# A change to a kernel

A Trainium2 kernel in raw Bass. Each change is traced through the code before it is run; then its result is given, and at the end why.

## The inputs

From the reference program:

~~~python
kernel_name = 'mk_prb_d2_jaxref_r8_8cc7d2'
~~~

The reference program's inputs, by name, type and shape:

~~~text
L0_attn_x: float32 [8, 512, 128]
L0_attn_W_qkv: float32 [128, 384]
L0_attn_b_qkv: float32 [384]
L0_ffn_sW1: float32 [1, 128, 512]
L0_ffn_sb1: float32 [1, 512]
L0_ffn_sW2: float32 [1, 512, 128]
L0_ffn_sb2: float32 [1, 128]
L0_ffn_rW1: float32 [15, 128, 256]
L0_ffn_rb1: float32 [15, 256]
L0_ffn_rW2: float32 [15, 256, 128]
L0_ffn_rb2: float32 [15, 128]
L0_ffn_gW: float32 [128, 15]
L0_ffn_gb: float32 [15]
L1_attn_norm_w: float32 [128]
L1_attn_norm_b: float32 [128]
L1_attn_in_proj_w: float32 [128, 512]
L1_attn_conv_w: float32 [256, 4]
L1_attn_conv_b: float32 [256]
L1_attn_x_proj_w: float32 [256, 160]
L1_attn_dt_proj_w: float32 [128, 256]
L1_attn_dt_proj_b: float32 [256]
L1_attn_A_log: float32 [256, 16]
L1_attn_D_param: float32 [256]
L1_attn_out_proj_w: float32 [256, 128]
L1_ffn_w_router: float32 [16, 128]
L1_ffn_gate_up_proj: float32 [16, 128, 512]
L1_ffn_down_proj: float32 [16, 256, 128]
L1_ffn_w_gate: float32 [256, 128]
L1_ffn_w_up: float32 [256, 128]
L1_ffn_w_down: float32 [128, 256]
~~~

## The kernel

This version passes the check below. Parts that the changes do not touch are left out, as marked.

~~~python
import concourse.bass as bass
from concourse import mybir
from contextlib import ExitStack, contextmanager
F32 = mybir.dt.float32
BF16 = mybir.dt.bfloat16
I32 = mybir.dt.int32
ALU = mybir.AluOpType
ACT = mybir.ActivationFunctionType
AX = mybir.AxisListType
P = 128
B, L, D = 8, 512, 128
T = L // P
NT = B * T
H, HD = 16, 8
LN_EPS = 1e-5
Q_ROWS = [0, 0, 0, 1, 1, 2]
K_ROWS = [0, 1, 2, 0, 1, 0]
SR = 96
MR = SR + 3
HH = H // 2
VW = 32
class Chain:
    def __init__(self, eng, sem, base=0):
        self.eng, self.sem, self.base, self.n = eng, sem, base, 0
# ... lines 25 to 35 left out
def gather_rows(nc, R, tag, slot, b, got, arrived, which):
    K = slot.shape[1]
    for r in which:
        t, k = divmod(r, K)
# ... lines 40 to 45 stand in the diff
            return own.enter_context(nc.sbuf_tensor(name, shape, dt))
        def ps(name, shape, dt=F32):
            return own.enter_context(nc.psum_tensor(name, shape, dt))
        def sem(name):
            return nc.alloc_semaphore(name)
        E = A["gW"].shape[1]
# ... lines 52 to 78 left out
        stacks_zero = sem("stacks_zero")
# ... lines 80 to 85 left out
        block = own.enter_context(nc.Block())
        @block.sync
        def _(sp):
# ... lines 89 to 97 left out
            def load_x(b, u, first):
                if not first:
                    sp.wait_ge(summed, b - 1)
                sp.dma_start(x_t[:, u], x_d[bass.ds(b, 1)].rearrange("o p t d -> (o p) t d")).then_inc(x_in[u], 16)
            def copy_xn(b, u):
                sp.wait_ge(xn_done, b + 1)
                sp.dma_start(R["xn"][:, bass.ds(b * T, T), :], xn_t[:, u]).then_inc(xn_out[u], 16)
                sp.wait_ge(T_kept, b + 1)
                sp.dma_start(R["xnT"][:, bass.ds(b * L, L)], xT_t[:, u]).then_inc(xT_out[u], 16)
            def store_qk(b, u):
                sp.wait_ge(part3, b + 1)
                for n, dst in ((0, R["q_dram"]), (1, R["k_dram"])):
                    sp.dma_start(dst[bass.ds(b, 1)].rearrange("o c p t -> (o p) c t"), qk_p[:, u, n]).then_inc(qk_out[u], 16)
# ... lines 111 to 117 left out
            with sp.Fori(1, B // 2 - 1) as i:
# ... lines 119 to 122 left out
            for b in (B - 2, B - 1):
                copy_xn(b, b % 2)
                store_qk(b - 1, 1 - b % 2)
# ... lines 126 to 131 stand in the diff
        def _(pool):
            ident = R["ident"]
            nc.gpsimd.memset(minus_half[:], -0.5).then_inc(half_set, 1)
            pool.wait_ge(half_set, 1)
            nc.gpsimd.memset(ident[:], 0.0).then_inc(ident_set, 1)
            pool.wait_ge(ident_set, 1)
            nc.gpsimd.affine_select(out=ident[:], in_=ident[:], compare_op=ALU.not_equal, fill=1.0, base=0,
                                    pattern=[[-1, P]], channel_multiplier=1).then_inc(ident_set, 1)
            for n, stacks in enumerate((R["qs"], R["ks"])):
                nc.gpsimd.memset(stacks[:].bitcast(F32), 0.0).then_inc(stacks_zero, 1)
            pool.wait_ge(weights_in, 16 * (4 + 2 * HD))
            for n in range(2):
                nc.gpsimd.tensor_copy(wqk[:, n].rearrange("k (c h) -> k c h", c=HD),
                                      wqkv[:, n * D:(n + 1) * D].rearrange("k (h c) -> k c h", c=HD)).then_inc(w_turned, 1)
            with pool.Fori(0, B // 2) as i:
                for u in range(2):
                    b = i * 2 + u
                    rows = bass.ds(b * T, T)
# ... lines 150 to 152 left out
                    nc.gpsimd.tensor_tensor(R["acc"][:, rows, :], x_t[:, u], xn_t[:, u], ALU.add).then_inc(summed, 1)
        @block.vector
        def _(dve):
            dve.wait_ge(weights_in, 16 * (4 + 2 * HD))
# ... lines 157 to 239 left out
                    last = nc.tensor.transpose(p_T[:, t * P:(t + 1) * P], xn_t[:, u, t], R["ident"][:])
# ... lines 241 to 258 left out
def attention(nc, ctx, A, R):
    with ExitStack() as own:
        def sb(name, shape, dt):
            return own.enter_context(nc.sbuf_tensor(name, shape, dt))
        def ps(name, shape, dt=F32):
            return own.enter_context(nc.psum_tensor(name, shape, dt))
        def sem(name):
            return nc.alloc_semaphore(name)
        qs, ks = R["qs"], R["ks"]
# ... lines 268 to 273 left out
        at = sb("at", [P, 2, H, T, HD], F32)
        att = sb("att", [P, 2, T, D], F32)
        nmax = sb("nmax", [P, T, H], F32)
        nres = sb("nres", [P, T, HH], F32)
        nmp = sb("nmp", [P, T, 3, HH], BF16)
        nmT = sb("nmT", [3 * HH, L], BF16)
        p_st = ps("p_st", [P, 2, 2, L])
        p_s = ps("p_s", [P, 2, L])
        p_o = ps("p_o", [P, L])
# ... lines 283 to 289 stand in the diff
        o_kept, to_done, at_done, added = sem("o_kept"), sem("to_done"), sem("at_done"), sem("added")
        at_out, at_in = sem("at_out"), sem("at_in")
# ... lines 292 to 294 left out
        nm_in = [sem(f"nm_in{h}") for h in range(2)]
        identb_set, scattered, loaded = sem("identb_set"), sem("scattered"), sem("aloaded")
# ... lines 297 to 328 stand in the diff
            for h in range(2):
                place_max(0, 0, h, 1 + h)
            sp.wait_ge(zeros_set, 1)
            for table in (R["atable"], R["btable"]):
                n = table.shape[0] // P
# ... lines 334 to 339 stand in the diff
                sp.wait_ge(at_done, b * 4 + 4)
                sp.dma_start(R["at_dram"][u].rearrange("(h p c) -> p h c", h=H, p=P),
                             at[:, u].rearrange("p h t c -> p h (t c)")).then_inc(at_out, 16)
                sp.wait_ge(at_out, b * 16 + 16)
                sp.dma_start(att[:, u], R["at_dram"][u].rearrange("(t p d) -> p t d", t=T, p=P)).then_inc(at_in, 16)
            def batch(b, u, first=False, maxima=True, stacks=True):
# ... lines 346 to 352 stand in the diff
            for u in range(2):
                batch(u, u, first=True)
            with sp.Fori(1, B // 2 - 1) as i:
# ... lines 356 to 359 left out
            sp.wait_ge(loaded, 16)
        @block.gpsimd
        def _(pool):
            nc.gpsimd.memset(ones[:], 1.0).then_inc(ones_set, 1)
            nc.gpsimd.memset(zeros[:], 0.0).then_inc(zeros_set, 1)
            nc.gpsimd.tensor_copy(R["identb"][:], R["ident"][:]).then_inc(identb_set, 1)
            nc.gpsimd.memset(va[:], 0.0).then_inc(va_zero, 1)
            pool.wait_ge(va_zero, 1)
            nc.gpsimd.memset(va[:, :, :, :, HD], 1.0).then_inc(va_zero, 1)
            def place_v(b, u):
                nc.gpsimd.tensor_copy(va[:, u, :, :, 0:HD],
                                      R["v"][:, bass.ds(b * T, T), :].rearrange("p t (h c) -> p t h c", c=HD)).then_inc(va_set, 1)
            def batch(b, u, more):
                rows = bass.ds(b * T, T)
                pool.wait_ge(at_in, b * 16 + 16)
                nc.gpsimd.tensor_tensor(R["acc"][:, rows, :], R["acc"][:, rows, :], att[:, u], ALU.add).then_inc(added, 1)
                if more:
                    place_v(b + 2, u)
# ... lines 378 to 393 left out
        def _(pe):
# ... lines 395 to 437 left out
                    last = nc.tensor.transpose(p_m[:, t * P:(t + 1) * P], os_t[:, t::T], R["ident"][:])
                last.then_inc(to_done, 1)
            def batch(b, u, i, first, more):
                for w in range(UNITS):
                    if w == 0:
                        pe.wait_ge(nm_in[0], b * 16 + 16)
                        pe.wait_ge(va_set, b + 1)
                        if more:
                            pe.wait_ge(stacked[1 - u][0], (i + u) * LOADS + LOADS)
                    if w == UNITS // 2:
                        if more:
                            pe.wait_ge(stacked[1 - u][1], (i + u) * LOADS + LOADS)
# ... lines 450 to 462 left out
                products(b, u, UNITS - 1, first)
                if more:
# ... lines 465 to 471 stand in the diff
                max_scores(0, 0, n, first=True)
# ... lines 473 to 478 stand in the diff
                for u in range(2):
                    batch(i * 2 + u, u, i, False, True)
# ... lines 481 to 483 left out
        def _(act):
            def batch(b, first):
                for w in range(UNITS):
                    for x in range(2):
                        act.wait_ge(st_done, b * (2 * UNITS) + 2 * w + x + 1)
                        if x == 0 and not (first and w < 2):
                            act.wait_ge(pv_done, b * UNITS + w - 1)
                        nc.scalar.activation(pr[:, w % 2, 2 * x:2 * x + 2], p_st[:, x], ACT.Exp).then_inc(exp_done, 1)
            batch(0, True)
            with act.Fori(1, B) as b:
                batch(b, False)
        @block.vector
        def _(dve):
# ... lines 497 to 502 left out
            def split_max(b, hf, steps):
                m, rest = nmax[:, :, hf * HH:(hf + 1) * HH], nres[:]
                part = [nmp[:, :, c] for c in range(3)]
                dve.wait_ge(max_done, b * SCORES + (hf + 1) * (SCORES // 2))
# ... lines 507 to 512 left out
                nc.vector.tensor_tensor(part[2], rest, part[1], ALU.subtract).then_inc(parts_done, 1)
# ... lines 514 to 577 left out
def route(nc, ctx, R, tag, w, E, K, TILES):
    gate, slot, chosen, owner = R[tag + "gate"], R[tag + "slot"], R[tag + "chosen"], R[tag + "owner"]
    with ExitStack() as own:
        def sb(name, shape, dt=F32):
            return own.enter_context(nc.sbuf_tensor(tag + name, shape, dt))
        def sem(name):
            return nc.alloc_semaphore(tag + name)
# ... lines 585 to 609 left out
        block = own.enter_context(nc.Block())
        @block.gpsimd
        def _(pool):
            exact = dict(allow_small_or_imprecise_dtypes=True)
            nc.gpsimd.iota(e_no[:], [[0, NT], [1, E]], base=0, channel_multiplier=0, **exact).then_inc(tables, 1)
            nc.gpsimd.memset(ones[:], 1.0).then_inc(tables, 1)
            nc.gpsimd.memset(reset[:], 1.0).then_inc(tables, 1)
            pool.wait_ge(tables, 3)
            nc.gpsimd.memset(reset[:, :, 0], 0.0).then_inc(tables, 1)
            nc.gpsimd.affine_select(out=below[:], in_=ones[:], compare_op=ALU.is_gt, fill=0.0, base=0,
                                    pattern=[[1, P]], channel_multiplier=-1).then_inc(tables, 1)
            nc.gpsimd.iota(t_rows[:], [[0, E], [P, NT]], base=0, channel_multiplier=0, **exact).then_inc(tables, 1)
            nc.gpsimd.iota(tile_no[:], [[1, TILES], [0, E]], base=0, channel_multiplier=0, **exact).then_inc(tables, 1)
        @block.tensor
        def _(pe):
            pe.wait_ge(tables, 7)
            pe.wait_ge(picked_set, 1)
            nc.tensor.matmul(p_rank[:], below[:], picked[:], start=True, stop=True)
            nc.tensor.matmul(p_total[:], ones[:], picked[:], start=True, stop=True).then_inc(counted, 1)
# ... lines 629 to 670 left out
def softmax_weights(nc, ctx, R, E):
    with ExitStack() as own:
        def sem(name):
            return nc.alloc_semaphore(name)
        top = own.enter_context(nc.sbuf_tensor("r_top", [P, 3, NT], F32))
        logits, weights = R["logits"], R["weights"]
        chain, shifted, expd = sem("r_chain"), sem("r_shifted"), sem("r_expd")
        block = own.enter_context(nc.Block())
# ... lines 679 to 681 left out
        def _(dve):
            steps = Chain(dve, chain)
            steps.add(nc.vector.tensor_reduce(top[:, 0], logits[:], AX.X, ALU.max))
            steps.settle()
            nc.vector.tensor_tensor(weights[:], logits[:], by_row(top[:, 0]), ALU.subtract).then_inc(shifted, 1)
            dve.wait_ge(expd, 1)
            steps.add(nc.vector.tensor_reduce(top[:, 1], weights[:], AX.X, ALU.add))
            steps.settle()
            steps.add(nc.vector.reciprocal(top[:, 2], top[:, 1]))
            steps.settle()
            nc.vector.tensor_tensor(weights[:], weights[:], by_row(top[:, 2]), ALU.mult)
        @block.scalar
        def _(act):
            act.wait_ge(shifted, 1)
            nc.scalar.activation(weights[:], weights[:], ACT.Exp).then_inc(expd, 1)
# ... lines 697 to 699 left out
PER_LOAD = 4
def load_first(sp, R, tag, w1_d, loaded):
    sp.dma_start(R[tag + "w1"][:], w1_d.rearrange("e p f -> p e f")).then_inc(loaded, 16)
def load_second(sp, R, tag, w2_d, loaded):
    E, C = w2_d.shape[0], w2_d.shape[1] // P
    starts = range(0, E, PER_LOAD)
    for lo in starts:
        hi = min(lo + PER_LOAD, E)
# ... lines 708 to 710 left out
def expert_tiles(nc, R, tag, TILES, E, table_in, table_out, gated):
# ... lines 712 to 714 left out
    CF = W2.shape[1] // E
    owner = R[tag + "owner"]
    GROUPS = TILES // GROUP
    with ExitStack() as own:
        def sb(name, shape, dt=F32):
            return own.enter_context(nc.sbuf_tensor(tag + name, shape, dt))
        def sem(name):
            return nc.alloc_semaphore(tag + name)
# ... lines 723 to 735 left out
        x_turned, x_kept, w1_kept, w2_kept, h_done, sil_done, hid_done, y_done, y_kept = (
# ... lines 737 to 739 left out
        block = own.enter_context(nc.Block())
        def all_groups(eng, group, lo=0, hi=GROUPS):
# ... lines 742 to 769 left out
        def _(pe):
# ... lines 771 to 775 left out
                    last = nc.tensor.transpose(p_x[:, n * P:(n + 1) * P], xs[:, u % 3, n], R["ident"][:])
                last.then_inc(x_turned, 1)
            def hidden(g, u, n, first):
                if n == 0:
                    pe.wait_ge(x_kept, g + 1)
                pe.wait_ge(w1_kept, g * GROUP + n + 1)
                if not (first and u == 0):
                    pe.wait_ge(hid_done, g * GROUP + n - GROUP + 1)
                for c in range(C1):
                    last = nc.tensor.matmul(p_h[n][:, c], w1[:, n, c * P:(c + 1) * P], xT[:, u % 2, n * P:(n + 1) * P],
                                            start=True, stop=True)
                last.then_inc(h_done, 1)
# ... lines 788 to 811 left out
        def _(act):
# ... lines 813 to 822 left out
            def group(g, u, i, first):
# ... lines 824 to 827 left out
                for n in range(GROUP):
# ... lines 829 to 833 left out
                    else:
# ... lines 835 to 837 left out
                        for c in range(CF):
                            last = nc.scalar.activation(hid[:, u % 2, n, c], p_h[n][:, c], ACT.Gelu,
                                                        bias=b1[:, u % 3, n, c:c + 1])
                        last.then_inc(hid_done, 1)
# ... lines 842 to 847 left out
        def _(dve):
            def copy_weights(g, u, n, e, first):
                if not (first and u == 0):
                    dve.wait_ge(h_done, g * GROUP + n - GROUP + 1)
                nc.vector.tensor_copy(w1[:, n], W1[:, bass.ds(e, 1), :]).then_inc(w1_kept, 1)
                if n == 0 and not (first and u < 3):
                    dve.wait_ge(y_done, g - 2)
                if not gated:
                    nc.vector.tensor_copy(b1[:, u % 3, n], R["b1T"][:, bass.ds(e * CF, CF)]).then_inc(w2_kept, 1)
                nc.vector.tensor_copy(w2[:, u % 3, n], W2[:, bass.ds(e * CF, CF), :]).then_inc(w2_kept, 1)
            def hide(g, u, n, first):
                dve.wait_ge(sil_done, g * GROUP + n + 1)
                if n == 0 and not (first and u < 2):
                    dve.wait_ge(y_done, g - 1)
                nc.vector.tensor_tensor(hid[:, u % 2, n], sil[:, n], p_h[n][:, CF:C1], ALU.mult).then_inc(hid_done, 1)
            def group(g, u, i, first):
                _, e = nc.values_load_multi_w_load_instructions(
                    owner[0:1, bass.ds(g * GROUP, GROUP)], engines=[dve.engine], min_val=0, max_val=E - 1)
                for n in range(GROUP):
                    if gated and not (first and u == 0):
                        hide(g - 1, (u - 1) % 6, n, first and u > 0)
                    copy_weights(g, u, n, e[n], first)
            all_groups(dve, group)
# ... lines 871 to 904 stand in the diff
    with ExitStack() as own:
        def sb(name, shape, dt=F32):
            return own.enter_context(nc.sbuf_tensor("s_" + name, shape, dt))
        def sem(name):
            return nc.alloc_semaphore("s_" + name)
        hs = sb("hs", [P, 2, CS, L])
        gs = sb("gs", [P, T, E + 1])
        gT = sb("gT", [E + 1, L])
        p_h = own.enter_context(nc.psum_tensor("s_p_h", [P, 4, L], F32))
        p_g = own.enter_context(nc.psum_tensor("s_p_g", [E + 1, L], F32))
# ... lines 915 to 921 stand in the diff
            loads = load_second(sp, R, "a", A["rW2"], loaded)
# ... lines 923 to 928 stand in the diff
                        pe.wait_ge(hs_done, b * CS + c + 1 - CS)
                    nc.tensor.matmul(p_h[:, c], R["sw1"][:, c * P:(c + 1) * P], R["xnT"][:, bass.ds(b * L, L)],
                                     start=True, stop=True).then_inc(h_done, 1)
                pe.wait_ge(gs_done, b + 1)
                for t in range(T):
                    last = nc.tensor.transpose(p_g[:, t * P:(t + 1) * P], gs[:, t], R["ident"][:])
                last.then_inc(g_turned, 1)
            def output(b, u, first):
                pe.wait_ge(hs_done, b * CS + CS)
                pe.wait_ge(g_kept, b + 1)
                if not first:
                    pe.wait_ge(o_added, b - 1)
                for t in range(T):
                    tok = slice(t * P, (t + 1) * P)
                    for c in range(CS):
                        nc.tensor.matmul(p_o[:, u, t], hs[:, u, c, tok], R["sw2"][:, c], start=c == 0, stop=False)
                    last = nc.tensor.matmul(p_o[:, u, t], gT[:, tok], R["b2"][:], start=False, stop=True)
                last.then_inc(o_done, 1)
            for u in range(2):
                hidden(u, u == 0)
                output(u, u, True)
            with pe.Fori(1, B // 2) as i:
                for u in range(2):
                    hidden(i * 2 + u, False)
# ... lines 953 to 958 stand in the diff
                    if c == 0 and not first:
                        act.wait_ge(o_done, b - 1)
                    nc.scalar.activation(hs[:, u, c], p_h[:, c], ACT.Gelu, bias=R["b1T"][:, S0 + c:S0 + c + 1]).then_inc(hs_done, 1)
            for u in range(2):
                batch(u, u, True)
            with act.Fori(1, B // 2) as i:
                for u in range(2):
# ... lines 966 to 971 stand in the diff
                nc.vector.tensor_copy(gs[:], R["gates"][:, bass.ds(b * T, T), :]).then_inc(gs_done, 1)
            def batch(b, u, first, more=True):
                dve.wait_ge(g_turned, b + 1)
                if not first:
                    dve.wait_ge(o_done, b)
                nc.vector.tensor_copy(gT[:], p_g[:]).then_inc(g_kept, 1)
                if more:
                    gates(b + 1, False)
                dve.wait_ge(o_done, b + 1)
                rows = R["acc"][:, bass.ds(b * T, T), :]
                nc.vector.tensor_tensor(rows, rows, p_o[:, u], ALU.add).then_inc(o_added, 1)
# ... lines 983 to 990 left out
def norm_chain(nc, dve, pool_wait, steps, src, xc, sq, stat, out, out_sem, rstd):
# ... lines 992 to 1003 left out
    nc.vector.tensor_scalar(stat[:, 1], stat[:, 2], 1.0 / D, LN_EPS, ALU.mult, ALU.add).then_inc(pool_wait, 1)
    rstd()
    nc.vector.tensor_tensor(out, xc, by_token(stat[:, 3]), ALU.mult).then_inc(out_sem, 1)
TAPS = 4
DI = 256
NC = DI // P
NS = 16
DR = 128
def norm_and_mix(nc, ctx, A, R):
    E = A["w_router"].shape[0]
    with ExitStack() as own:
        def sb(name, shape, dt=F32):
            return own.enter_context(nc.sbuf_tensor("m_" + name, shape, dt))
        def sem(name):
            return nc.alloc_semaphore("m_" + name)
# ... lines 1019 to 1042 left out
        w_in, r_turned, r_kept, wtap_set, set_up = sem("w_in"), sem("r_turned"), sem("r_kept"), sem("wtap_set"), sem("set_up")
# ... lines 1044 to 1047 left out
        block = own.enter_context(nc.Block())
# ... lines 1049 to 1072 left out
        def _(pool):
# ... lines 1074 to 1078 left out
            for b in range(B):
                u, rows = b % 2, slice(b * T, (b + 1) * T)
# ... lines 1081 to 1157 left out
            nc.tensor.transpose(p_g[:].rearrange("p t e -> p (t e)")[:, 0:E], rrows[:], R["ident"][0:E, 0:E]).then_inc(r_turned, 1)
# ... lines 1159 to 1166 left out
                    last = nc.tensor.transpose(p_T[:, 0, t * P:(t + 1) * P], xn_t[:, u, t], R["ident"][:])
# ... lines 1168 to 1172 left out
                    last = nc.tensor.transpose(p_T[:, 1, t * P:(t + 1) * P], h_t[:, u, t], R["ident"][:])
# ... lines 1174 to 1198 left out
        def _(act):
            act.wait_ge(w_in, LOADS)
            def batch(b, u, i, first):
# ... lines 1202 to 1210 left out
                for c in range(4):
                    act.wait_ge(c_done, b * 4 + c + 1)
                    if c < NC:
                        nc.scalar.activation(R["u"][:, c, bass.ds(b * L, L)], p_c[:, c], ACT.Silu, bias=convb[:, c:c + 1]).then_inc(c_kept, 1)
                    else:
                        nc.scalar.activation(R["g"][:, c - NC, bass.ds(b * L, L)], p_c[:, c], ACT.Silu).then_inc(c_kept, 1)
# ... lines 1217 to 1221 left out
def step_sizes(nc, ctx, A, R):
    with ExitStack() as own:
        def sb(name, shape, dt=F32):
            return own.enter_context(nc.sbuf_tensor("d_" + name, shape, dt))
        def sem(name):
            return nc.alloc_semaphore("d_" + name)
        BC = 2 * NS
# ... lines 1229 to 1231 left out
        dtb = sb("dtb", [P, NC])
        dr = sb("dr", [P, L])
        first = sb("first", [3 * BC, L], BF16)
# ... lines 1235 to 1237 left out
        z_pos = sb("z_pos", [P, NC, L])
        z_ln = sb("z_ln", [P, NC, L])
        p_dr = own.enter_context(nc.psum_tensor("d_p_dr", [P, L], F32))
        p_bc = own.enter_context(nc.psum_tensor("d_p_bc", [3 * BC, L], F32))
# ... lines 1242 to 1248 stand in the diff
        LOADS = 16 * (2 + NC)
        @block.sync
        def _(sp):
            sp.dma_start(xpw[:], A["x_proj_w"].rearrange("(c p) n -> p c n", p=P)).then_inc(w_in, 16)
            sp.dma_start(dtw[:], A["dt_proj_w"]).then_inc(w_in, 16)
            for c in range(NC):
                sp.dma_start(dtb[:, c:c + 1], A["dt_proj_b"][c * P:(c + 1) * P].unsqueeze(1)).then_inc(w_in, 16)
            sp.dma_start(R["opw"][:], A["out_proj_w"].rearrange("(c p) d -> p c d", p=P)).then_inc(later_in, 16)
            for c in range(NC):
                sp.dma_start(R["dpar"][:, c:c + 1], A["D_param"][c * P:(c + 1) * P].unsqueeze(1)).then_inc(later_in, 16)
            sp.wait_ge(later_in, 16 * (1 + NC))
        @block.gpsimd
        def _(pool):
            pool.wait_ge(w_in, LOADS)
            nc.gpsimd.tensor_copy(bcw[:], xpw[:, :, DR:].unsqueeze(2).to_broadcast([P, NC, 3, BC])).then_inc(bcw_set, 1)
            for b in range(2):
# ... lines 1265 to 1270 stand in the diff
                    gather_rows(nc, R, "b", R["bslot"], b + 2, got[:, b % 2], arrived[b % 2], range(T))
        @block.tensor
        def _(pe):
            pe.wait_ge(w_in, LOADS)
            pe.wait_ge(bcw_set, 1)
            def batch(b, is_first):
                tok = bass.ds(b * L, L)
                if not is_first:
# ... lines 1279 to 1282 left out
                if not is_first:
                    pe.wait_ge(split, b * 4)
                for c in range(NC):
                    last = nc.tensor.matmul(p_bc[:], bcw[:, c].rearrange("p r n -> p (r n)"), R["u"][:, c, tok],
                                            start=c == 0, stop=c == NC - 1)
# ... lines 1288 to 1294 stand in the diff
            batch(0, True)
            with pe.Fori(1, B) as b:
                batch(b, False)
        @block.scalar
        def _(act):
            def set_pick(r):
                part = slice(r * BC, (r + 1) * BC)
                nc.scalar.activation(R["pick"][part], R["ident"][part, part].unsqueeze(2).to_broadcast([BC, BC, P]), ACT.Copy)
            set_pick(0)
            act.wait_ge(w_in, LOADS)
            nc.scalar.activation(R["A_neg"][:], R["A_log"][:], ACT.Exp).then_inc(a_exp, 1)
            def batch(b, is_first):
                act.wait_ge(z_done, b + 1)
                if not is_first:
                    act.wait_ge(d_done, b)
# ... lines 1310 to 1319 stand in the diff
            batch(0, True)
            set_pick(1)
            batch(1, False)
            set_pick(2)
            with act.Fori(2, B) as b:
                batch(b, False)
        @block.vector
        def _(dve):
            dve.wait_ge(a_exp, 1)
            nc.vector.tensor_scalar(R["A_neg"][:], R["A_neg"][:], -1.0, None, ALU.mult)
            def batch(b, is_first):
                tok = bass.ds(b * L, L)
                dve.wait_ge(dr_done, b + 1)
                if not is_first:
                    dve.wait_ge(z_done, b)
                nc.vector.tensor_copy(dr[:], p_dr[:]).then_inc(dr_kept, 1)
                dve.wait_ge(bc_done, b + 1)
                nc.vector.tensor_copy(first[:], p_bc[:]).then_inc(split, 1)
                dve.wait_ge(split, b * 4 + 1)
                nc.vector.tensor_tensor(rest[:], p_bc[:], first[:], ALU.subtract).then_inc(split, 1)
                nc.vector.tensor_copy(R["bc"][0:BC, tok], first[0:BC])
                dve.wait_ge(split, b * 4 + 2)
                nc.vector.tensor_copy(first[BC:2 * BC], rest[BC:2 * BC])
                nc.vector.tensor_copy(first[2 * BC:], rest[2 * BC:]).then_inc(split, 1)
# ... lines 1344 to 1349 stand in the diff
                nc.vector.tensor_tensor(rows, rows, got[:, u], ALU.add).then_inc(taken, 1)
            batch(0, True)
# ... lines 1352 to 1354 left out
            with dve.Fori(1, B // 2) as i:
# ... lines 1356 to 1358 left out
def state_space(nc, ctx, A, R):
    with ExitStack() as own:
        def sb(name, shape, dt=F32):
            return own.enter_context(nc.sbuf_tensor("y_" + name, shape, dt))
        def sem(name):
            return nc.alloc_semaphore("y_" + name)
        BC = 2 * NS
# ... lines 1366 to 1375 left out
        p_b = own.enter_context(nc.psum_tensor("y_p_b", [P, 2, L], F32))
# ... lines 1377 to 1379 left out
        (du_done, b_done, c_done, b_kept, da_done, dbu_done, dbu_dve, h_done, hc_done, y_sum, yu, yz_done, o_done, o_added) = (
            sem(n) for n in ("du_done", "b_done", "c_done", "b_kept", "da_done", "dbu_done", "dbu_dve", "h_done",
                             "hc_done", "y_sum", "yu", "yz_done", "o_done", "o_added"))
        dl_done = sem("dl_done")
        block = own.enter_context(nc.Block())
# ... lines 1385 to 1396 left out
            def batch(b, u, first):
                pool.wait_ge(du_done, b + 1)
                for n in range(NS):
                    pool.wait_ge(b_kept, b * NS + n + 1)
                    for c in range(NC):
                        if on_pool(n, c):
                            if not (first and n < 2):
                                pool.wait_ge(h_done, b * NS * NC + (n - 2) * NC + c + 1)
                            nc.gpsimd.tensor_tensor(dbu[:, n % 2, c], du[:, u, c], bs[:, n % 2], ALU.mult).then_inc(dbu_done, 1)
# ... lines 1406 to 1427 left out
                    nc.tensor.matmul(p_y[:, c], R["ident"][:], hc[:, n % 2, c], start=n == 0, stop=n == NS - 1).then_inc(y_sum, 1)
# ... lines 1429 to 1436 left out
            def batch(b, u, first, before=True, after=True):
                for n in range(NS):
                    if n + 1 < NS:
                        spread_b(b, n + 1, first)
                    elif after:
                        spread_b(b + 1, 0, False)
                    spread_c(b, n, first)
                    if n >= 2:
                        gather(b, n - 2, first)
                    elif before:
                        gather(b - 1, NS - 2 + n, False)
                    if n == 5 and before:
                        project(b - 1, 1 - u, isinstance(b, int) and b == 1)
# ... lines 1450 to 1490 left out
        def _(dve):
# ... lines 1492 to 1528 left out
            def add_out(b):
                rows = R["acc"][:, bass.ds(b * T, T), :]
                dve.wait_ge(o_done, b + 1)
                nc.vector.tensor_tensor(rows, rows, p_o[:], ALU.add).then_inc(o_added, 1)
# ... lines 1533 to 1556 left out
def shared_raw(A, R):
    CF = A["w_gate"].shape[0] // P
# ... lines 1559 to 1564 left out
def shared_gated(nc, ctx, A, R):
    F = A["w_gate"].shape[0]
    CF = F // P
    with ExitStack() as own:
        def sb(name, shape, dt=F32):
            return own.enter_context(nc.sbuf_tensor("v_" + name, shape, dt))
        def sem(name):
            return nc.alloc_semaphore("v_" + name)
# ... lines 1573 to 1580 left out
        w_turned, w_kept, gate_done, up_done, sil_done, hid_done, o_done, o_added = (
            sem(n) for n in ("w_turned", "w_kept", "gate_done", "up_done", "sil_done", "hid_done", "o_done", "o_added"))
        scored, scaled, scattered, loaded = sem("scored"), sem("scaled"), sem("scattered"), sem("bloaded")
        block = own.enter_context(nc.Block())
        @block.gpsimd
        def _(pool):
            pool.wait_ge(scaled, 1)
            scatter_rows(nc, R, "b", R["bslot"], range(NT), scattered)
            pool.wait_ge(scattered, 16 * NT)
        @block.sync
        def _(sp):
            load_first(sp, R, "b", A["gate_up"], loaded)
            sp.wait_ge(w_turned, 3)
            loads = 1 + load_second(sp, R, "b", A["down"], loaded)
            sp.wait_ge(loaded, 16 * loads)
        @block.tensor
        def _(pe):
            pe.wait_ge(R["shared_in"], 48)
            for m in range(3):
                if m > 0:
                    pe.wait_ge(w_kept, m)
                for c in range(CF):
                    last = nc.tensor.transpose(p_w[:, 0, c], raw[:, m, c], R["ident"][:])
                last.then_inc(w_turned, 1)
# ... lines 1605 to 1613 stand in the diff
            def output(b, u, first):
                pe.wait_ge(hid_done, b + 1)
                if not first:
                    pe.wait_ge(o_added, b - 1)
                for t in range(T):
                    for c in range(CF):
# ... lines 1620 to 1632 stand in the diff
            def batch(b, first):
                act.wait_ge(gate_done, b + 1)
                if not first:
                    act.wait_ge(hid_done, b)
                nc.scalar.activation(sil[:], p_h[:, 0], ACT.Silu).then_inc(sil_done, 1)
            batch(0, True)
            with act.Fori(1, B) as b:
                batch(b, False)
        @block.vector
        def _(dve):
            for m in range(3):
                dve.wait_ge(w_turned, m + 1)
                nc.vector.tensor_copy(wT[:, m], p_w[:, 0]).then_inc(w_kept, 1)
# ... lines 1646 to 1665 stand in the diff
        block = own.enter_context(nc.Block())
        @block.sync
        def _(sp):
            sp.dma_start(out.rearrange("b (t p) d -> p (b t) d", p=P), R["acc"][:]).then_inc(stored, 16)
            sp.wait_ge(stored, 16)
@contextmanager
def signals_of_a_part(nc):
    before = nc.snapshot_sems()
# ... lines 1674 to 1676 left out
def two_layers(nc, A, out):
    E0, K0, E1 = A["gW"].shape[1], 3, A["w_router"].shape[0]
    tiles0, tiles1 = whole(most_tiles(K0 * B * L, E0)), whole(most_tiles(B * L, E1))
    CF0, CS = A["rb1"].shape[1] // P, A["sb1"].shape[1] // P
    def dram(name, shape, dt=F32):
        return nc.dram_tensor(name, shape, dt).ap()
    with ExitStack() as ctx:
        R = {}
        def keep(scope, name, shape, dt=F32, tag="sb"):
            R[name] = scope.enter_context(nc.sbuf_tensor(name + "_" + tag, shape, dt))
# ... lines 1687 to 1689 left out
        for tag, E, K, tiles in (("a", E0, K0, tiles0), ("b", E1, 1, tiles1)):
            keep(ctx, tag + "gate", [P, K, NT])
            keep(ctx, tag + "slot", [P, K, NT], I32)
            keep(ctx, tag + "chosen", [P, NT, E])
            keep(ctx, tag + "owner", [P, tiles], I32)
            R[tag + "table"] = dram(tag + "_table", [tiles * P, D])
            R[tag + "answers"] = dram(tag + "_answers", [tiles * P, D])
        R["q_dram"], R["k_dram"] = dram("q_parts", [B, 3, P, L], BF16), dram("k_parts", [B, 3, P, L], BF16)
        R["at_dram"], R["nm_dram"] = dram("heads_out", [2, L * D]), dram("max_rows", [2, 3 * HH, L], BF16)
        with ExitStack() as first, signals_of_a_part(nc):
            keep(first, "xn", [P, NT, D])
            keep(first, "xnT", [P, B * L])
# ... lines 1702 to 1722 stand in the diff
            R["shared_in"] = nc.alloc_semaphore("shared_in")
            keep(states, "opw", [P, NC, D])
            keep(states, "dpar", [P, NC])
            keep(states, "u", [P, NC, B * L])
            keep(states, "g", [P, NC, B * L])
            keep(states, "A_log", [P, NC, NS])
            keep(states, "A_neg", [P, NC, NS])
            with ExitStack() as experts:
# ... lines 1731 to 1773 left out
~~~

## The check

Each version is built for the chip and then run in the instruction-level simulator with its race detector on. The run must end, and the outputs must be finite and agree with the reference within bounds. A version can fail by a data race, a semaphore race, a deadlock, NaN or inf, wrong values, a read of memory that it has not written, or a refusal by the build. The simulator fills memory that was never written with NaN and refuses most reads of bytes that still belong to an earlier tile.

## Change 1, to the kernel above

~~~diff
--- before.py
+++ after.py
@@ -40,6 +40,18 @@
         nc.gpsimd.indirect_dma_start(
             out=got[:, r], out_offset=None, in_=R[tag + "answers"],
             in_offset=bass.IndirectOffsetOnAxis(ap=slot[:, k, b * T + t:b * T + t + 1], axis=0)).then_inc(arrived, 16)
+ROW_RUNS = [(0, 3), (3, 5), (5, 6)]
+def load_stacks(sp, R, b, u, hf):
+    hs, cols = slice(hf * HH, (hf + 1) * HH), slice(hf * HH * L, (hf + 1) * HH * L)
+    for name, rows in (("q", Q_ROWS), ("k", K_ROWS)):
+        src, dst = R[name + "_dram"].rearrange("b c (p h) t -> b c p (h t)", p=HD), R[name + "s"]
+        for lo, hi in ROW_RUNS:
+            c = rows[lo]
+            if rows[hi - 1] == c:
+                part = src[bass.ds(b, 1), c, :, cols].to_broadcast([hi - lo, HD, HH * L])
+            else:
+                part = src[bass.ds(b, 1), c:c + hi - lo, :, cols].rearrange("o c p t -> (o c) p t")
+            sp.dma_start(dst[HD * lo:HD * hi, u, hs].rearrange("p h t -> p (h t)"), part).then_inc(R["stacked"][u][hf], 16)
 def norm_and_project(nc, ctx, A, R):
     with ExitStack() as own:
         def sb(name, shape, dt):
@@ -126,6 +138,11 @@
             store_qk(B - 1, 1)
             for u in range(2):
                 sp.wait_ge(qk_out[u], 32 * (B // 2))
+            sp.wait_ge(stacks_zero, 2)
+            for u in range(2):
+                for hf in range(2):
+                    load_stacks(sp, R, u, u, hf)
+            for u in range(2):
                 sp.wait_ge(xn_out[u], 16 * (B // 2))
                 sp.wait_ge(xT_out[u], 16 * (B // 2))
         @block.gpsimd
@@ -283,7 +300,7 @@
         p_m = ps("p_m", [P, L])
         p_to = p_m[:].rearrange("p (t g c) -> p t g c", t=T, g=4)
         p_nm = p_m[0:3 * HH, 0:L // 2].bitcast(BF16)
-        stacked = [[sem(f"stacked{u}{h}") for h in range(2)] for u in range(2)]
+        stacked = R["stacked"]
         ones_set, ones_in, va_zero, va_set = sem("ones_set"), sem("ones_in"), sem("va_zero"), sem("va_set")
         s_done, max_done = sem("s_done"), sem("max_done")
         st_done, exp_done, pv_done = sem("st_done"), sem("exp_done"), sem("pv_done")
@@ -297,32 +314,16 @@
         zeros_set, cleared = sem("zeros_set"), sem("cleared")
         UNITS = 4 * T
         SCORES = H * T
-        ROW_RUNS = [(0, 3), (3, 5), (5, 6)]
         LOADS = 2 * len(ROW_RUNS) * 16
-        q_v = R["q_dram"].rearrange("b c (p h) t -> b c p (h t)", p=HD)
-        k_v = R["k_dram"].rearrange("b c (p h) t -> b c p (h t)", p=HD)
         block = own.enter_context(nc.Block())
         @block.sync
         def _(sp):
-            def stack(b, u, hf):
-                hs, cols = slice(hf * HH, (hf + 1) * HH), slice(hf * HH * L, (hf + 1) * HH * L)
-                for src, dst, rows in ((q_v, qs, Q_ROWS), (k_v, ks, K_ROWS)):
-                    for lo, hi in ROW_RUNS:
-                        c = rows[lo]
-                        if rows[hi - 1] == c:
-                            part = src[bass.ds(b, 1), c, :, cols].to_broadcast([hi - lo, HD, HH * L])
-                        else:
-                            part = src[bass.ds(b, 1), c:c + hi - lo, :, cols].rearrange("o c p t -> (o c) p t")
-                        sp.dma_start(dst[HD * lo:HD * hi, u, hs].rearrange("p h t -> p (h t)"), part).then_inc(stacked[u][hf], 16)
             def place_max(b, u, h, n):
                 sp.wait_ge(nmT_kept, n)
                 sp.dma_start(R["nm_dram"][h], nmT[:]).then_inc(nm_out, 16)
                 sp.wait_ge(nm_out, n * 16)
                 sp.dma_start(qs[SR:MR, u, h * HH:(h + 1) * HH],
                              R["nm_dram"][h].rearrange("(c j) t -> c j t", c=3)).then_inc(nm_in[h], 16)
-            for u in range(2):
-                for hf in range(2):
-                    stack(u, u, hf)
             sp.wait_ge(ones_set, 1)
             for u in range(2):
                 sp.dma_start(ks[SR:MR, u], ones[:].unsqueeze(1).to_broadcast([3, H, L])).then_inc(ones_in, 16)
@@ -334,6 +335,7 @@
                 sp.dma_start(table.rearrange("(p a) d -> p a d", p=P),
                              zeros[:].unsqueeze(1).to_broadcast([P, n, D])).then_inc(cleared, 16)
             load_first(sp, R, "a", A["rW1"], loaded)
+            load_shared_expert(sp, A, R, A["rW1"].shape[0])
             def reshape_out(b, u, first):
                 if not first:
                     sp.wait_ge(added, b - 1)
@@ -346,7 +348,7 @@
                 for hf in range(2):
                     if stacks:
                         sp.wait_ge(pv_done, b * UNITS + (hf + 1) * (UNITS // 2))
-                        stack(b + 2, u, hf)
+                        load_stacks(sp, R, b + 2, u, hf)
                     if maxima:
                         place_max(b + 1, 1 - u, hf, b * 2 + 3 + hf)
                 reshape_out(b, u, first)
@@ -465,7 +467,6 @@
                     turn_max(b + 1, 1, b * 4 + 3)
                 turn_out(b, 3, more)
             pe.wait_ge(identb_set, 1)
-            pe.wait_ge(ones_in, 32)
             for hf in range(2):
                 pe.wait_ge(stacked[0][hf], LOADS)
             for n in range(SCORES):
@@ -473,6 +474,7 @@
                 if n == SCORES // 2 + 4:
                     turn_max(0, 0, None)
             turn_max(0, 1, None)
+            pe.wait_ge(ones_in, 32)
             batch(0, 0, 0, True, True)
             batch(1, 1, 0, False, True)
             with pe.Fori(1, B // 2 - 1) as i:
@@ -871,34 +873,14 @@
             if gated:
                 for n in range(GROUP):
                     hide(GROUPS - 1, (GROUPS - 1) % 6, n, False)
-def expert_biases(nc, ctx, A, R, E):
-    CF, CS = A["rb1"].shape[1] // P, A["sb1"].shape[1] // P
-    with ExitStack() as own:
-        rows = own.enter_context(nc.sbuf_tensor("b_rows", [E * CF + CS, P], F32))
-        p_b = own.enter_context(nc.psum_tensor("p_b", [P, E * CF + CS], F32))
-        b_in, b_turned, w_in = (nc.alloc_semaphore(n) for n in ("b_in", "b_turned", "sw_in"))
-        g_set = nc.alloc_semaphore("g_set")
-        block = own.enter_context(nc.Block())
-        @block.sync
-        def _(sp):
-            sp.dma_start(rows[0:E * CF], A["rb1"].rearrange("e (c p) -> (e c) p", p=P)).then_inc(b_in, 16)
-            sp.dma_start(rows[E * CF:], A["sb1"].rearrange("o (c p) -> (o c) p", p=P)).then_inc(b_in, 16)
-            sp.dma_start(R["b2"][0:E], A["rb2"]).then_inc(w_in, 16)
-            sp.dma_start(R["b2"][E:E + 1], A["sb2"]).then_inc(w_in, 16)
-            sp.dma_start(R["sw1"][:], A["sW1"].rearrange("o p f -> (o p) f")).then_inc(w_in, 16)
-            sp.dma_start(R["sw2"][:], A["sW2"].rearrange("o (c p) d -> (o p) c d", p=P)).then_inc(w_in, 16)
-            sp.wait_ge(w_in, 64)
-        @block.tensor
-        def _(pe):
-            pe.wait_ge(b_in, 32)
-            n = E * CF + CS
-            nc.tensor.transpose(p_b[:], rows[:], R["ident"][0:n, 0:n]).then_inc(b_turned, 1)
-        @block.vector
-        def _(dve):
-            nc.vector.memset(R["gates"][:, :, E], 1.0).then_inc(g_set, 1)
-            nc.vector.tensor_tensor(R["gates"][:, :, 0:E], R["achosen"][:], R["weights"][:], ALU.mult).then_inc(g_set, 1)
-            dve.wait_ge(b_turned, 1)
-            nc.vector.tensor_copy(R["b1T"][:], p_b[:])
+def load_shared_expert(sp, A, R, E):
+    E2 = R["b1rows"].shape[0] - A["sb1"].shape[1] // P
+    sp.dma_start(R["b1rows"][0:E2], A["rb1"].rearrange("e (c p) -> (e c) p", p=P)).then_inc(R["biases_in"], 16)
+    sp.dma_start(R["b1rows"][E2:], A["sb1"].rearrange("o (c p) -> (o c) p", p=P)).then_inc(R["biases_in"], 16)
+    sp.dma_start(R["b2"][0:E], A["rb2"]).then_inc(R["biases_in"], 16)
+    sp.dma_start(R["b2"][E:E + 1], A["sb2"]).then_inc(R["biases_in"], 16)
+    sp.dma_start(R["sw1"][:], A["sW1"].rearrange("o p f -> (o p) f")).then_inc(R["biases_in"], 16)
+    sp.dma_start(R["sw2"][:], A["sW2"].rearrange("o (c p) d -> (o p) c d", p=P)).then_inc(R["biases_in"], 16)
 def shared_expert(nc, ctx, A, R, E):
     CS = R["sw2"].shape[1]
     S0 = R["b1T"].shape[1] - CS
@@ -915,7 +897,8 @@
         p_o = own.enter_context(nc.psum_tensor("s_p_o", [P, 2, T, D], F32))
         h_done, hs_done, gs_done, g_turned, g_kept, o_done, o_added = (
             sem(n) for n in ("h_done", "hs_done", "gs_done", "g_turned", "g_kept", "o_done", "o_added"))
-        loaded = sem("loaded")
+        loaded, b_turned, b_kept = sem("loaded"), sem("b_turned"), sem("b_kept")
+        p_g0 = own.enter_context(nc.psum_tensor("s_p_g0", [P, P], F32))
         block = own.enter_context(nc.Block())
         @block.sync
         def _(sp):
@@ -923,6 +906,9 @@
             sp.wait_ge(loaded, 16 * loads)
         @block.tensor
         def _(pe):
+            pe.wait_ge(R["biases_in"], 16 * 6)
+            n = R["b1rows"].shape[0]
+            nc.tensor.transpose(p_g0[:, 0:n], R["b1rows"][:], R["ident"][0:n, 0:n]).then_inc(b_turned, 1)
             def hidden(b, first):
                 for c in range(CS):
                     if not first:
@@ -953,6 +939,7 @@
                     output(i * 2 + u, u, False)
         @block.scalar
         def _(act):
+            act.wait_ge(b_kept, 3)
             def batch(b, u, first):
                 for c in range(CS):
                     act.wait_ge(h_done, b * CS + c + 1)
@@ -966,6 +953,11 @@
                     batch(i * 2 + u, u, False)
         @block.vector
         def _(dve):
+            nc.vector.memset(R["gates"][:, :, E], 1.0).then_inc(b_kept, 1)
+            nc.vector.tensor_tensor(R["gates"][:, :, 0:E], R["achosen"][:], R["weights"][:], ALU.mult).then_inc(b_kept, 1)
+            dve.wait_ge(b_turned, 1)
+            nc.vector.tensor_copy(R["b1T"][:], p_g0[:, 0:R["b1rows"].shape[0]]).then_inc(b_kept, 1)
+            dve.wait_ge(b_kept, 3)
             def gates(b, first):
                 if not first:
                     dve.wait_ge(g_turned, b)
@@ -1242,7 +1234,7 @@
         p_z = own.enter_context(nc.psum_tensor("d_p_z", [P, NC, L], F32))
         w_in, bcw_set, a_exp, dr_done, dr_kept, bc_done, z_done, z_read, z_chain, ln_done, d_done = (
             sem(n) for n in ("w_in", "bcw_set", "a_exp", "dr_done", "dr_kept", "bc_done", "z_done", "z_read", "z_chain", "ln_done", "d_done"))
-        split, later_in = sem("split"), sem("later_in")
+        split, later_in, pos_done = sem("split"), sem("later_in"), sem("pos_done")
         got = sb("got", [P, 2, T, D])
         arrived, taken = [sem(f"arrived{u}") for u in range(2)], sem("taken")
         block = own.enter_context(nc.Block())
@@ -1265,6 +1257,7 @@
                 gather_rows(nc, R, "b", R["bslot"], b, got[:, b], arrived[b], range(T))
             for b in range(B):
                 pool.wait_ge(ln_done, b + 1)
+                pool.wait_ge(pos_done, b + 1)
                 nc.gpsimd.tensor_tensor(R["delta"][:, :, b * L:(b + 1) * L], z_pos[:], z_ln[:], ALU.add).then_inc(d_done, 1)
                 if b + 2 < B:
                     pool.wait_ge(taken, b + 1)
@@ -1288,7 +1281,8 @@
                 last.then_inc(bc_done, 1)
                 pe.wait_ge(dr_kept, b + 1)
                 if not is_first:
-                    pe.wait_ge(z_read, b * 2)
+                    pe.wait_ge(z_read, b)
+                    pe.wait_ge(pos_done, b)
                 for c in range(NC):
                     last = nc.tensor.matmul(p_z[:, c], dtw[:, c * P:(c + 1) * P], dr[:], start=True, stop=True)
                 last.then_inc(z_done, 1)
@@ -1310,10 +1304,7 @@
                 for c in range(NC):
                     last = nc.scalar.activation(z_abs[:, c], p_z[:, c], ACT.Abs, bias=dtb[:, c:c + 1])
                 last.then_inc(z_read, 1)
-                for c in range(NC):
-                    last = nc.scalar.activation(z_pos[:, c], p_z[:, c], ACT.Relu, bias=dtb[:, c:c + 1])
-                last.then_inc(z_read, 1)
-                act.wait_ge(z_read, b * 2 + 2)
+                act.wait_ge(z_read, b + 1)
                 nc.scalar.activation(z_exp[:], z_abs[:], ACT.Exp, scale=-1.0).then_inc(z_chain, 1)
                 act.wait_ge(z_chain, b + 1)
                 nc.scalar.activation(z_ln[:], z_exp[:], ACT.Ln, bias=1.0).then_inc(ln_done, 1)
@@ -1344,6 +1335,12 @@
                 dve.wait_ge(split, b * 4 + 3)
                 nc.vector.tensor_copy(R["bc"][BC:2 * BC, tok], first[BC:2 * BC])
                 nc.vector.tensor_tensor(R["bc"][2 * BC:, tok], rest[2 * BC:], first[2 * BC:], ALU.subtract).then_inc(split, 1)
+                dve.wait_ge(z_done, b + 1)
+                if not is_first:
+                    dve.wait_ge(d_done, b)
+                for c in range(NC):
+                    last = nc.vector.tensor_scalar(z_pos[:, c], p_z[:, c], dtb[:, c:c + 1], 0.0, ALU.add, ALU.max)
+                last.then_inc(pos_done, 1)
             def add_experts(i, u):
                 dve.wait_ge(arrived[u], i * (16 * T) + 16 * T)
                 rows = R["acc"][:, bass.ds((i * 2 + u) * T, T), :]
@@ -1605,9 +1602,9 @@
             pe.wait_ge(w_kept, 3)
             def hidden(b, first):
                 tok = bass.ds(b * L, L)
-                for m, done in ((0, gate_done), (1, up_done)):
+                for m, done, read in ((0, gate_done, sil_done), (1, up_done, hid_done)):
                     if not first:
-                        pe.wait_ge(hid_done, b)
+                        pe.wait_ge(read, b)
                     for c in range(CF):
                         last = nc.tensor.matmul(p_h[:, m, c], wT[:, m, c], R["xnT"][:, tok], start=True, stop=True)
                     last.then_inc(done, 1)
@@ -1620,13 +1617,18 @@
                         last = nc.tensor.matmul(p_o[:, u, t], hid[:, u, c, t * P:(t + 1) * P], wT[:, 2, c],
                                                 start=c == 0, stop=c == CF - 1)
                 last.then_inc(o_done, 1)
-            for u in range(2):
-                hidden(u, u == 0)
-                output(u, u, True)
-            with pe.Fori(1, B // 2) as i:
-                for u in range(2):
-                    hidden(i * 2 + u, False)
+            hidden(0, True)
+            hidden(1, False)
+            output(0, 0, True)
+            hidden(2, False)
+            output(1, 1, True)
+            with pe.Fori(1, B // 2 - 1) as i:
+                for u in range(2):
+                    hidden(i * 2 + u + 1, False)
                     output(i * 2 + u, u, False)
+            hidden(B - 1, False)
+            output(B - 2, 0, False)
+            output(B - 1, 1, False)
         @block.scalar
         def _(act):
             nc.scalar.activation(score[:], R["bgate"][:, 0], ACT.Sigmoid).then_inc(scored, 1)
@@ -1646,20 +1648,24 @@
             dve.wait_ge(scored, 1)
             nc.vector.tensor_tensor(R["xn"][:], R["xn"][:], score[:].unsqueeze(2).to_broadcast([P, NT, D]),
                                     ALU.mult).then_inc(scaled, 1)
-            def batch(b, u, first):
+            def hide(b, u, first):
                 dve.wait_ge(up_done, b + 1)
                 dve.wait_ge(sil_done, b + 1)
                 if not first:
                     dve.wait_ge(o_done, b - 1)
                 nc.vector.tensor_tensor(hid[:, u], sil[:], p_h[:, 1], ALU.mult).then_inc(hid_done, 1)
+            def add_out(b, u):
                 dve.wait_ge(o_done, b + 1)
                 rows = R["acc"][:, bass.ds(b * T, T), :]
                 nc.vector.tensor_tensor(rows, rows, p_o[:, u], ALU.add).then_inc(o_added, 1)
-            for u in range(2):
-                batch(u, u, True)
+            hide(0, 0, True)
+            hide(1, 1, True)
+            add_out(0, 0)
             with dve.Fori(1, B // 2) as i:
                 for u in range(2):
-                    batch(i * 2 + u, u, False)
+                    hide(i * 2 + u, u, False)
+                    add_out(i * 2 + u - 1, 1 - u)
+            add_out(B - 1, 1)
 def store_acc(nc, ctx, R, out):
     with ExitStack() as own:
         stored = nc.alloc_semaphore("stored")
@@ -1702,21 +1708,23 @@
             keep(first, "logits", [P, NT, E0])
             keep(first, "weights", [P, NT, E0])
             keep(first, "aw1", [P, E0, CF0 * P])
+            keep(first, "b1rows", [E0 * CF0 + CS, P])
+            keep(first, "b1T", [P, E0 * CF0 + CS])
+            keep(first, "b2", [E0 + 1, D])
+            keep(first, "sw1", [P, CS * P])
+            keep(first, "sw2", [P, CS, D])
+            R["biases_in"] = nc.alloc_semaphore("biases_in")
             with ExitStack() as heads:
                 keep(heads, "v", [P, NT, D])
                 keep(heads, "qs", [P, 2, H, L], BF16)
                 keep(heads, "ks", [P, 2, H, L], BF16)
+                R["stacked"] = [[nc.alloc_semaphore(f"stacked{u}{h}") for h in range(2)] for u in range(2)]
                 norm_and_project(nc, ctx, A, R)
                 softmax_weights(nc, ctx, R, E0)
                 route(nc, ctx, R, "a", R["weights"][:], E0, K0, tiles0)
                 attention(nc, ctx, A, R)
             keep(first, "aw2", [P, E0 * CF0, D])
             keep(first, "gates", [P, NT, E0 + 1])
-            keep(first, "b1T", [P, E0 * CF0 + CS])
-            keep(first, "b2", [E0 + 1, D])
-            keep(first, "sw1", [P, CS * P])
-            keep(first, "sw2", [P, CS, D])
-            expert_biases(nc, ctx, A, R, E0)
             shared_expert(nc, ctx, A, R, E0)
             expert_tiles(nc, R, "a", tiles0, E0, R["atable"], R["aanswers"], False)
         with ExitStack() as states:
~~~

### Trace

**Step 1. Hunks in order.**
- `load_stacks` becomes global: it writes `qs`/`ks` rows 0..47 and increments `R["stacked"]`.
- norm_and_project, sync: waits `stacks_zero` for 2, then loads stacks for batches 0 and 1.
- attention: `stacked` comes from `R`; the initial loads go; `load_shared_expert` is added on sync; PE's `ones_in` wait moves past the first `max_scores`.
- `expert_biases` is removed. Its transpose, memset and product move into shared_expert with `p_g0`, `b_turned`, `b_kept`.
- step_sizes: the Relu into `z_pos` moves from ACT to DVE; `pos_done` is new and `z_read` counts 1 per batch.
- shared_gated: PE and DVE are software-pipelined; the gate product waits on `sil_done`.
- two_layers: `b1rows`, `b1T`, `b2`, `sw1`, `sw2` are kept earlier; `biases_in` and `stacked` are allocated.

**Step 2. Early stack loads.** Could a load read DRAM before the q/k parts land? Sync first waits `qk_out[u]` for 32*4 = 128, two stores of 16 for each of four batches, which is every increment per slot. Could the zero fill land afterwards? There are two memsets, each with `.then_inc(stacks_zero, 1)`, and the wait is for 2. Each (u, hf) issues 3 runs for q and 3 for k, so 6*16 = 96 = `LOADS`. PE in attention waits `stacked[0][hf]` for 96. The batch b+2 loads bring 192, matching `(i + u) * LOADS + LOADS`. The loads may outlive their block, but the destinations live in `heads` and the sources in DRAM, so neither is released meanwhile.

**Step 3. The moved `ones_in` wait.** Do the first maxima read `ks[SR:MR]`, rows 96..98, while the ones DMA writes them? The body of `max_scores` is left out. In steady state `qs[SR:MR]` of a slot still holds an older batch's maxima when the next are computed, so a product over those rows would corrupt the new maxima. That favours operands stopping at or below 96, but it is not shown. `batch(0, ...)`, which needs the ones, still follows the wait.

**Step 4. Shared weights.** `load_shared_expert` issues six DMAs: 96 on `biases_in`. PE in shared_expert waits 16*6 before reading `b1rows`, `b2`, `sw1` or `sw2`. All five buffers are opened in `first` before attention, and `E2` = rows - CS = E0*CF0 splits the bias rows correctly. DVE waits `b_turned` before copying `p_g0` to `b1T`; ACT waits `b_kept` for 3, and only DVE increments it, three times. DVE also waits 3 before copying `gates`, covering the same-engine read after write. expert_tiles reads `b1T` in a later block.

PSUM here: `p_h` takes 4 banks, `p_g` 1, `p_o` (2*4*128*4 = 4 KiB) 2, and `p_g0` 512 bytes in the eighth. That fits, and the transpose shares no bank with the others. SBUF growth during attention is `sw1` and `sw2` at CS*512 bytes each plus small rows; `p_h[:, c]` bounds CS by 4, so about 5 KiB. The total cannot be formed from printed lines.

**Step 5. shared_gated pipeline.**
- First trips, PE: hidden 0, hidden 1, output 0, hidden 2, output 1. DVE: hide 0, hide 1, add 0, then hide 2, add 1.
- hidden(1) waits `sil_done` 1 for the gate bank and `hid_done` 1 for the up bank; each is the last reader of those banks. ACT waits `hid_done` b before rewriting `sil`.
- hide(2) waits `o_done` 1, so output 0 has read `hid[:,0]`. output(2) waits `o_added` 1: add 0 has emptied `p_o[:,0]`.
- Middle trip, i=2, u=0: PE runs hidden 5, output 4. output 4 needs `hid_done` 5 and `o_added` 3; DVE gives hide 4 after add 2, so both arrive.
- Tail: hidden 7, output 6, output 7. hide 7 needs `up_done` 8 and `o_done` 6; add 6 precedes add 7.

No cycle appears, and each reused bank has a wait.

**Step 6. step_sizes, counts.** PE for batch b >= 1 waits `z_read` b and `pos_done` b before rewriting `p_z`, so both readers are done. Pool waits `ln_done` and `pos_done` at b+1 before the add; DVE waits `d_done` b before rewriting `z_pos`. `dtb` reaches DVE through `a_exp`, incremented after ACT's `w_in` wait. The new `tensor_scalar` takes an fp32 PSUM input, a [P,1] pointer and an immediate, writing SBUF: legal.

Can DVE waiting on `d_done` lock up with pool waiting on `taken`? For b=2, DVE needs `d_done` 2, and pool reaches that only after `taken` 1. That needs `add_experts` for batch 0 before batch 2. The lines holding it (1352-1354, 1356-1358) are left out; nothing follows the loop, so no add is placed after the loop. No cycle is shown. DVE's `z_done` wait is met because `dr_kept` and the p_bc work precede it.

**Step 7. step_sizes, the bank itself.** `p_z` is [P, NC, L] fp32: 2 KiB per c, one bank each. After PE's `z_done` b+1:
- ACT: `nc.scalar.activation(z_abs[:, c], p_z[:, c], ACT.Abs, ...)` for c = 0, 1, incrementing `z_read`.
- DVE: `nc.vector.tensor_scalar(z_pos[:, c], p_z[:, c], ...)` for c = 0, 1, incrementing `pos_done`.

Is one ordered behind the other? DVE's waits in the batch are `dr_done`, `bc_done`, `split`, `z_done` and `d_done` b; the last concerns the previous batch. ACT's printed waits are `z_done` and `d_done` b, also the previous batch. DVE never waits for `z_read` b+1, and no printed ACT wait names `pos_done`. In batch 0 both are released by the same `z_done` 1; batch 7 has the same shape. DVE may come later because of its split work, but that is timing, not an edge.

The Trainium skill's page "PSUM — Partial Sum Buffer" says two engines on one bank and quadrant at once collide, ScalarE reading against VectorE reading included, and that readers mostly get wrong data. Before the change both readings were on ACT's queue. So this is an unordered two-engine access to one bank in all four quadrants. As neither side writes, a detector looking only for write conflicts would stay silent.

**Step 8. Weighing.** Stack loads, shared weights and the gated pipeline close on their counts. The `ones_in` move rests on unseen operands. The fault met first is the pair of unordered ACT and DVE reads of the `p_z` banks, present in every batch; the forecast is a bank conflict reported as a race. The doubt is whether reads against reads are checked. Should it pass, those reads remain the riskiest access, closed only against PE by `pe.wait_ge(z_read, b)` and `pe.wait_ge(pos_done, b)`.

Verdict before the run: it fails with a data race (chance of passing: 45 in 100).

### Result

The version failed with a data race.

~~~text
PsumBankConflict: PSUM bank conflict (core 0): DVE READ(d_p_z) and the earlier Activation READ(d_p_z) both use PSUM bank 2, partitions 0-31, and nothing orders them: the earlier instruction is Activation instruction #749 and engine DVE is only synchronized with Activation instructions through #748.
Prior Instruction I-13908 : ACT Activation wait:S[d_z_done]>=1 out=[dt.float32@d_z_abs_set:[[1024, 128], [1, 512]]] in=[dt.float32@d_p_z_set:[[1024, 128], [1, 512]], dt.float32@d_dtb_set:[[2, 128], [1, 1]], 1, 0] func=ActivationFunctionType.Abs 
Current Instruction I-13959 : DVE TensorScalarPtr wait:S[d_z_done]>=1 out=[dt.float32@d_z_pos_set:[[1024, 128], [1, 512]]] in=[dt.float32@d_p_z_set:[[1024, 128], [1, 512]], dt.float32@d_dtb_set:[[2, 128], [1, 1]], 0] op0=AluOpType.add reverse0=False op1=AluOpType.max reverse1=False apply_transpose=False is_tensor_scalar_addr=False is_scalar_tensor_tensor=False is_tensor_tensor_scan=False negate_second_output=False 
~~~

## Trying a fix

Step 7 found this fault. I-13908 (`ACT.Abs`) and I-13959 (`TensorScalarPtr`) both read `d_p_z` in PSUM bank 2, released only by `z_done` 1. DVE knows Activation through #748, not #749. DVE needs ACT's existing `z_read` count b+1 before its reads.

~~~diff
--- before.py
+++ after.py
@@ -1337,4 +1337,5 @@
                 nc.vector.tensor_tensor(R["bc"][2 * BC:, tok], rest[2 * BC:], first[2 * BC:], ALU.subtract).then_inc(split, 1)
                 dve.wait_ge(z_done, b + 1)
+                dve.wait_ge(z_read, b + 1)
                 if not is_first:
                     dve.wait_ge(d_done, b)
~~~

ACT increments `z_read` once per batch after both Abs reads, so DVE's reads follow them. PE waits `pos_done` b before rewriting `p_z`, which puts the next Abs reads behind DVE's. ACT waits for nothing later in DVE's same batch, so no cycle forms and counts stay exact. The remaining risk is the left-out order of `add_experts` against `taken`, or a fault in `shared_gated` not reached before; both seem small. Chance of passing: 88 in 100.

The patched version passed the check.

The pass confirms that the added `dve.wait_ge(z_read, b + 1)` cures the fault and adds no deadlock in the simulator; the version was not run on a chip. It gives up the overlap of VectorE on bank `c = 0` with ScalarE on `c = 1`. The kept `z_done` wait now adds no order, since `z_read` at `b + 1` follows it. The mirror place would be `act.wait_ge(pos_done, b + 1)` before the Abs. The forecast's ease about `add_experts` leaned on left-out lines.

## Why change 1 failed

The rule is that two engines' reads of one PSUM bank and quadrant need an order. It comes from the checker's message and from the Trainium skill's PSUM page. Before the change both reads sat on ScalarE's single queue.

A chip can be harmed: that page reports `PSUM_COLLISION` and mostly wrong data for readers that overlap. VectorE's split work may delay its read, but nothing guarantees that (not run).

The trace in hindsight. Step 7 decided it with "DVE never waits for `z_read` b+1", and its finding holds. The recounted values hold too: 96 for `LOADS`, 96 on `biases_in`, eight banks in shared_expert, and `o_added` 3 before output 4.

Step 3 rests on the unseen operands of `max_scores`. Step 6's "nothing follows the loop" rests on left-out lines, so its conclusion about `add_experts` was a guess. The patched version keeps both places and passes, so the checker objects to neither.

The failing run settles Step 8's doubt: the checker does test reads against reads. The pass shows that no second fault that the check reports was hidden behind the first.

To carry over. When a change puts two accesses to one PSUM bank and quadrant on different engines, look for an order between them, direct or through other engines, whichever bytes they touch; a shared wait on the producer gives none, and read against read counts as a bank conflict.
